# A change to a kernel

A Trainium2 kernel in raw Bass. Each change is traced through the code before it is run; then its result is given, and at the end why.

## The inputs

From the reference program:

~~~python
kernel_name = 'mk_decoder_preln_d1_seqx_r8_6c8fbd'
~~~

The reference program's inputs, by name, type and shape:

~~~text
x: float32 [2, 512, 128]
ctx_1024: float32 [2, 32, 128]
L0_attn_W_qkv: float32 [128, 384]
L0_attn_b_qkv: float32 [384]
L0_attn_W_out: float32 [128, 128]
L0_attn_b_out: float32 [128]
L0_attn_rel_emb_k: float32 [129, 8]
L0_attn_rel_emb_v: float32 [129, 8]
L0_xattn_conv_w: float32 [4, 128, 128]
L0_xattn_conv_b: float32 [128]
L0_ffn_Wq: float32 [128, 128]
L0_ffn_Wk_c: float32 [128, 32]
L0_ffn_Wv_c: float32 [128, 32]
L0_ffn_Wk: float32 [32, 128]
L0_ffn_Wv: float32 [32, 128]
L0_ffn_Wo: float32 [128, 128]
L0_ffn_W_shared_in: float32 [128, 512]
L0_ffn_W_shared_out: float32 [256, 128]
L0_ffn_W1_shared: float32 [128, 512]
L0_ffn_W2_experts: float32 [8, 256, 128]
L0_ffn_Wg_gate: float32 [128, 2]
L0_ffn_We_gate: float32 [128, 8]
L0_ffn_group_bias: float32 [2]
L0_ffn_expert_bias: float32 [8]
L0_ffn_norm1_w: float32 [128]
L0_ffn_norm2_w: float32 [128]
~~~

## The kernel

This version passes the check below. Parts that the changes do not touch are left out, as marked.

~~~python
from contextlib import ExitStack
import concourse.bass as bass
from concourse import mybir
F32 = mybir.dt.float32
BF16 = mybir.dt.bfloat16
ALU = mybir.AluOpType
ACT = mybir.ActivationFunctionType
AX_X = mybir.AxisListType.X
P = 128
B, S, D, H = 2, 512, 128, 16
HD = D // H
NT = B * S // P
IT = S // P
TOK = B * S
R = 64
# ... lines 16 to 28 stand in the diff
LN_EPS, RMS_EPS = 1e-5, 1e-6
Q_SCALE = float(HD) ** -0.5
XW = P // IT
Y_BANKS = ((4, 5, 6), (0, 1, 7))
PAIRS = H // 2
# ... lines 34 to 36 left out
RING = 12
SILU_FIRST = 1
HID_FIRST = 3
CTX, RATE = 32, 4
# ... lines 41 to 50 stand in the diff
def second(u):
    return (1 if side(u) < 0 else 0), IT - 1
def regions(u, jt):
    lo, hi = (jt, jt + 1) if side(u) < 0 else (jt - 1, jt)
    parts = [(max(lo, 0), min(hi, IT - 1), 0), (0, lo - 1, 2), (hi + 1, IT - 1, 1)]
    return [(a, z - a + 1, c) for a, z, c in parts if z >= a]
def relative_plan():
    plan = [(-1, 0, "relk", 0, 0)]
    for n, k in enumerate((0, 1, 2)):
# ... lines 60 to 92 stand in the diff
            return ctx.enter_context(nc.sbuf_tensor(name, shape, dt))
        x = sb("x_sb", [P, NT, D])
        xn = sb("xn", [P, NT, D])
# ... lines 96 to 108 stand in the diff
        rows = sb("rows", [P, 7, D])
        cols = sb("cols", [P, 4])
# ... lines 111 to 115 left out
        std = sb("std", [P, NT])
        rstd = sb("rstd", [P, NT])
# ... lines 118 to 132 stand in the diff
        relk_parts = arena[0:2 * HD, 5120:5888].bitcast(BF16).rearrange("p (s t) -> p s t", s=3)
# ... lines 134 to 140 stand in the diff
        w_2 = wide[:, 1280:3328].rearrange("p (k n) -> p k n", k=2)
# ... lines 142 to 148 stand in the diff
        w_kc, w_vc = spare[:, 1280:1312], spare[:, 1312:1344]
# ... lines 150 to 163 left out
        ps = ctx.enter_context(nc.psum_tensor("ps", [P, 8, 512], F32))
        plan = relative_plan()
        ring, pair = bank_uses(plan)
        def picks_of(k):
            return k // 4, PICK_ORDER[k % 4]
        def col0(u):
            return S * (u // IT) + P * (u % IT)
# ... lines 171 to 181 stand in the diff
            shift_in conv_in memT_psum memT_ready comp_psum comp_ready
# ... lines 183 to 187 left out
            dve pool out_ready out_done""".split()
# ... lines 189 to 195 stand in the diff
                src = bass.AP(t["scr"].tensor, n * P * SLOTS * TOK + e * KR * TOK + c0,
                              [[TOK, KR], [2 * KR * TOK, H // 2], [1, w]])
                eng.dma_start(dst[64 * e:64 * e + KR, :, c0:c0 + w], src).then_inc(sm[op], 16)
# ... lines 199 to 208 left out
        def rope_steps():
            for su in range(-1, 4 * GROUPS + LEAD + 8 + LAG):
                n, it = divmod(su, 4)
# ... lines 212 to 218 left out
        def _(sp):
            for b in range(B):
                sp.dma_start(x[:, IT * b:IT * b + IT, :], t["x"][b].rearrange("(t p) d -> p t d", p=P)).then_inc(sm[ld_x[b]], 16)
            sp.dma_start(ident[:, :], t["ident"]).then_inc(sm["ld_id"], 16)
            sp.dma_start(w_qkv[:, :], t["w_qkv"]).then_inc(sm["ld_wq"], 16)
            sp.dma_start(cols[:, :], t["cols"]).then_inc(sm["ld_wq"], 16)
            sp.dma_start(sel[:, :, :, :], t["sel"]).then_inc(sm["ld_sel"], 16)
# ... lines 226 to 232 stand in the diff
                              (w_k, "w_k"), (w_v, "w_v"), (w_gate[:, 0:NG], "w_gg"), (w_gate[:, NG:], "w_ge")):
                sp.dma_start(dst, t[name]).then_inc(sm["ld_spare"], 16)
# ... lines 235 to 241 stand in the diff
                    sp.dma_start(q_op[KR + k:P:64, :, col0(u):col0(u) + P], neg_mT[:, k, u % 2, :]
                                 ).then_inc(sm[arrived[u % 2]], 16)
            sp.wait_ge(sm["scaled"], NT * PAIRS)
            sp.dma_start(w_in[0], t["w_sin"]).then_inc(sm["ld_wide"], 16)
            sp.dma_start(w_in[1], t["w_1"]).then_inc(sm["ld_wide"], 16)
# ... lines 247 to 265 left out
            for tt in range(NT):
                b, it = divmod(tt, IT)
# ... lines 268 to 271 left out
        def _(pool):
            chain = [0]
            def link(ins):
                chain[0] += 1
                ins.then_inc(sm["pool"], 1)
                pool.wait_ge(sm["pool"], chain[0])
            pool.memset(v_sb[:, :, :, :].rearrange("p t h w -> p (t h w)"), 0.0).then_inc(sm["v_clear"], 1)
            pool.wait_ge(sm["ld_wq"], 32)
            pool.tensor_scalar(w_qkv[:, 0:D], w_qkv[:, 0:D], Q_SCALE, None, ALU.mult).then_inc(sm["wq_ready"], 1)
            pool.tensor_scalar(cols[:, C_BQ:C_BQ + 1], cols[:, C_BQ:C_BQ + 1], Q_SCALE, None, ALU.mult).then_inc(sm["wq_ready"], 1)
            pool.wait_ge(sm["ld_rel"], 32)
            link(pool.tensor_copy(relk_parts[:, 0, :], relk_f))
            link(pool.tensor_tensor(relk_rest, relk_f, relk_parts[:, 0, :], ALU.subtract))
            link(pool.tensor_copy(relk_parts[:, 1, :], relk_rest))
# ... lines 286 to 305 stand in the diff
                               ALU.add).then_inc(sm["xb_ready"], 1)
            pool.wait_ge(sm["ld_spare"], 16 * 14)
            for w, ws in ((w_q, w_qs), (w_k, w_ks)):
                w, ws = (v.rearrange("p (n c) -> p n c", c=2) for v in (w, ws))
# ... lines 310 to 325 stand in the diff
                for slots, part in (((slice(0, 3), slice(0, 3)), (slice(3, 5), 0), (slice(5, 6), slice(1, 2))),
# ... lines 327 to 329 left out
                    pool.dma_start(t["scr"][n][:, slots, S:TOK], src).then_inc(sm[scr], 16)
# ... lines 331 to 336 left out
        def _(act):
            def ln_sqrt(done):
                for b in range(B):
                    act.wait_ge(sm["ln_var"], done + b + 1)
                    half = slice(IT * b, IT * b + IT)
# ... lines 342 to 356 left out
            def emptied(kind, u, n, k=0):
                act.wait_ge(sm["bank_full"], ring[(kind, u, n)] + k + 1)
                return 4 + (ring[(kind, u, n)] + k) % 3
            for kind, u, n in plan:
# ... lines 361 to 366 left out
                if kind == "pick":
                    of_k, two = picks_of(n)
                    for k, p in enumerate(two):
# ... lines 370 to 373 left out
                        else:
                            act.activation(q_op[:, p, u * S:u * S + S].rearrange("r (s i x) -> r i s x", s=IT, i=IT),
                                           ps[:, bank, :].rearrange("r (i s x) -> r i s x", s=IT, i=IT), ACT.Identity
                                           ).then_inc(sm["bank_free"], 1)
                if kind in ("rel_rows", "qk_rows"):
                    k, arrived = ((0, rel_row), (1, qk_row))[kind == "qk_rows"]
                    bank = emptied(kind, u, n)
# ... lines 381 to 390 stand in the diff
                        bank = emptied(kind, u, n, e)
                        if u >= 2:
                            act.wait_ge(sm["scaled"], PAIRS * (u - 1))
                        dst, tiles = ((eb0, IT), (eb1, IT - 1))[which]
                        act.activation(dst[u % 2][:, :, e, :, 16 * xg:16 * xg + 16],
                                       ps[:, bank, 0:16 * PAIRS * tiles].rearrange("y (x a i) -> y a i x", x=16, a=PAIRS), ACT.Exp
                                       ).then_inc(sm["bank_free"], 1)
# ... lines 398 to 425 stand in the diff
            def tile_sqrt(tt):
# ... lines 427 to 447 left out
            def first_part(n, b):
# ... lines 449 to 512 left out
        def _(dve):
            chain = [0]
            def link(ins):
                chain[0] += 1
                ins.then_inc(sm["dve"], 1)
                dve.wait_ge(sm["dve"], chain[0])
            def stats_of(tt):
                return dve.bn_stats(stats[:, tt, :], x[:, tt, :])
            def layernorm(done, left=range(IT)):
# ... lines 522 to 532 left out
                for b in range(B):
                    half = slice(IT * b, IT * b + IT)
# ... lines 535 to 540 left out
            def counted(ins):
                chain[0] += 1
                ins.then_inc(sm["dve"], 1)
                return chain[0]
            for b in range(B):
                cs = slice(b * S, b * S + S)
                done = []
# ... lines 548 to 551 left out
                for n in range(2):
                    dve.wait_ge(sm["dve"], done[n])
                    done.append(counted(dve.tensor_copy(parts[n][:, 1, cs], rest_of[n][b])))
                for n in range(2):
# ... lines 556 to 573 stand in the diff
                            i.then_inc(sm["pair_free"], 1)
# ... lines 575 to 608 stand in the diff
                dve.bn_stats(stats[:, tt, :], x[:, tt, :]).then_inc(sm["bn_done"], 1)
# ... lines 610 to 628 left out
            def rms_out(k, tt):
                dve.wait_ge(sm["rstd_done"], NT * (k + 1) + tt + 1)
                dst, gain, done = ((xn, R_N1, "ln_out"), (shifted, R_N2, "rms_done"))[k]
# ... lines 632 to 784 left out
        def _(pe):
# ... lines 786 to 796 left out
            def values(b):
                for it in range(IT):
                    tt = IT * b + it
                    i = pe.matmul(ps[:, V_BANKS[b], it * P:it * P + P], xnT[:, tt * P:tt * P + P], w_qkv[:, 2 * D:3 * D],
                                  start=True, stop=True)
                i.then_inc(sm["v_psum"], 1)
            values(0)
            def bank_of(kind, u, n, k=0):
                use = ring[(kind, u, n)] + k
                if use >= 3:
                    pe.wait_ge(sm["bank_free"], use - 2)
                return 4 + use % 3
# ... lines 809 to 819 stand in the diff
                    for part in range(3):
                        i = pe.matmul(ps[:, bank, :], sel[0:2 * HD, 3 + part, 0, :], relk_parts[:, part, :], start=(part == 0), stop=(part == 2))
                    i.then_inc(sm["bank_full"], 1)
# ... lines 823 to 825 left out
                if kind == "pick":
                    of_k, two = picks_of(n)
                    pe.wait_ge(sm["split_done"], 2 * u + of_k + 1)
                    into = [bank_of(kind, u, n, k) for k in range(2)]
                    for part in range(3):
                        for bank, p in zip(into, two):
# ... lines 832 to 834 left out
                            if part == 2:
                                i.then_inc(sm["bank_full"], 1)
                if kind == "rel":
# ... lines 838 to 847 stand in the diff
                            i = pe.matmul(ps[:, banks.start + e, j * RELS:j * RELS + RELS], q_op[64 * e:64 * e + KR, 3 * n + j, col0(u):col0(u) + P],
                                          rel_k[64 * e:64 * e + KR, ZERO - R:ZERO + R + 1], start=True, stop=True)
                    i.then_inc(sm["pair_full"], 1)
                if kind == "max":
# ... lines 852 to 857 left out
                    i.then_inc(sm["pair_full"], 1)
                if kind == "rel_rows":
                    if u == 0:
                        pe.wait_ge(sm["idbf_ready"], 1)
# ... lines 862 to 869 stand in the diff
                    if n == 0:
                        pe.wait_ge(sm[rel_row[u % 2]], 16 * (u // 2 + 1))
                    which, xg = divmod(n, 2)
                    it0, tiles = ((0, IT), second(u))[which]
                    delta = (0, side(u))[which]
                    into = [bank_of(kind, u, n, e) for e in range(2)]
                    for xx in range(16):
                        xi = 16 * xg + xx
                        w = P * delta - (XW * (u % IT) + xi) + ZERO
                        c = col0(u) + XW * it0 + xi
                        for e in range(2):
                            i = pe.matmul(ps[:, into[e], xx * PAIRS * tiles:(xx + 1) * PAIRS * tiles], rel_k[64 * e:64 * e + KR + 1, w:w + P],
                                          q_op[64 * e:64 * e + KR + 1, :, c:c + XW * (tiles - 1) + 1:XW], start=True, stop=True)
                            if xx == 15:
                                i.then_inc(sm["bank_full"], 1)
# ... lines 885 to 947 stand in the diff
                    bank = bank_of(kind, u, n)
                    pe.transpose(ps[:, bank, 0:P], xn[:, u, :], ident[:, :]).then_inc(sm["bank_full"], 1)
            pe.wait_ge(sm["bank_free"], ring[("back", NT - 1, 0)] + 1)
# ... lines 951 to 955 left out
            def attn_finish(src, w):
                for tt in range(NT + 2):
                    b, it = divmod(tt, IT)
# ... lines 959 to 1011 left out
            held, freed_n = [], [0]
# ... lines 1013 to 1021 left out
            def pick(n, p):
# ... lines 1023 to 1026 left out
                                  start=(part == 0), stop=(part == 2))
                i.then_inc(sm["ring_full"], 1)
# ... lines 1029 to 1034 stand in the diff
                    pick(1, p)
                    pick(0, p)
                    picked[p] = freed_n[0]
                if su is not None:
                    n, it = divmod(su, 4)
# ... lines 1040 to 1129 left out
def kernel(**inputs):
# ... lines 1131 to 1135 left out
    relk, relv = a["L0_attn_rel_emb_k"], a["L0_attn_rel_emb_v"]
# ... lines 1137 to 1140 left out
    one = lambda r: (np.arange(P) % 64 == r).astype(np.float32)
    sel = np.zeros((P, 6, 2, P), np.float32)
    for r in range(P):
        par, e, d = r // 16 % 2, r // 8 % 2, r % 8
# ... lines 1145 to 1155 stand in the diff
                          a["L0_xattn_conv_b"], a["L0_ffn_norm1_w"], a["L0_ffn_norm2_w"]])),
# ... lines 1157 to 1176 left out
~~~

## The check

Each version is built for the chip and then run in the instruction-level simulator with its race detector on. The run must end, and the outputs must be finite and agree with the reference within bounds. A version can fail by a data race, a semaphore race, a deadlock, NaN or inf, wrong values, a read of memory that it has not written, or a refusal by the build. The simulator fills memory that was never written with NaN and refuses most reads of bytes that still belong to an earlier tile.

## Change 1, to the kernel above

~~~diff
--- before.py
+++ after.py
@@ -16,13 +16,15 @@
 SLOTS = 6
 KR = HD * SLOTS
 KM = KR + 2
+KF = KM + 3 * IT
 Q_PARTS = (0, 1, 2, 0, 0, 1)
 K_PARTS = (0, 0, 0, 1, 2, 1)
 EXT = 512
 ZERO = 255
 VW = HD + 1
-VROW = 7 * VW
-CLASSES = 3 * VW
+VROW = HD + IT
+SLOTS_P = 16
+FIRST_W = 64
 RELS = 2 * R + 1
 DC, HID, NE, NG = 32, 256, 8, 2
 EPG = NE // NG
@@ -41,10 +43,13 @@
 CONV = CTX // RATE
 C_BQ, C_BK, C_ONE_REL, C_ONE_QK = range(4)
 R_BV, R_LO, R_HI, R_BOUT, R_CONV, R_N1, R_N2 = range(7)
-GROUP = 11
+GROUP = 12
 QK_BANKS = ((2, 3), (7, 0))
 V_BANKS = (1, 7)
 PAIR_BANKS = (slice(2, 4), slice(0, 2))
+SCORES_AT = (15, 16, 18, 19, 21, 22, 24, 25)
+BIAS_AT = (8, 11, 14, 17)
+PV_AT = (22, 24, 26, 29)
 PICK_ORDER = ((0, 2), (1, 3), (4, 6), (5, 7))
 def side(u):
     return -1 if u % IT < IT // 2 else 1
@@ -60,33 +65,54 @@
         plan.append((-1, 1 + n, "pick", 0, k))
     for k, t in ((3, 0), (4, 1), (5, 2), (6, 3), (7, 4)):
         plan.append((t, 3, "pick", 0, k))
-    plan.append((2, 4, "v1", 0, 0))
-    for k in range(8):
-        plan.append((5 + k, 3, "pick", 1, k))
-    plan.append((12, 3.5, "zero", 0, 0))
+    for k, t in enumerate((6, 9, 12, 13, 17, 23, 29, 34)):
+        plan.append((t, 3, "pick", 1, k))
+    plan += [(5, 9, "far_ones", 0, 0), (35, 9, "far_ones", 1, 0), (14, 4, "v1", 0, 0), (16, 3.5, "zero", 0, 0)]
     for u in range(NT):
         t = GROUP * u
         plan += [(t + j, 1, "rel", u, j) for j in range(3)]
         plan += [(t + 3 + p, 1, "max", u, p) for p in range(PAIRS)]
-        plan += [(t + 5, 4, "rel_rows", u, 0), (t + 6, 4, "factors", u, 0), (t + 13, 4, "qk_rows", u, 0)]
-        plan += [(t + 8 + q, 5, "bias", u, q) for q in range(4)]
-        plan += [(t + 16 + GROUP * p // PAIRS, 2, "scores", u, p) for p in range(PAIRS)]
-        plan += [(t + 24 + 2 * g, 6, "pv", u, g) for g in range(4)]
-        plan += [(t + 25 + 5 * f, 7, "crel", u, f) for f in range(2)]
-        plan += [(t + 27 + 5 * f, 8, "add", u, f) for f in range(2)]
-        plan += [(t + 33, 9, "ctx", u, 0), (t + 34, 1.5, "fin", u, 0), (t + 37, 9, "back", u, 0)]
+        plan += [(t + 3, 0, "far", u, 0)]
+        plan += [(t + 4, 4, "rel_rows", u, 0), (t + 7, 4, "far_rows", u, 0), (t + 12, 4, "qk_rows", u, 0)]
+        plan += [(t + BIAS_AT[q], 2, "bias", u, q) for q in range(4)]
+        plan += [(t + SCORES_AT[p], 2, "scores", u, p) for p in range(PAIRS)]
+        plan += [(t + PV_AT[g], 6, "pv", u, g) for g in range(4)]
+        plan += [(t + 30, 7, "crel", u, 0), (t + 31, 7, "crel", u, 1)]
+        plan += [(t + 30, 8, "ctx", u, 0), (t + 32, 5, "fin", u, 0), (t + 34, 1.5, "norm", u, 0), (t + 36, 4, "back", u, 0)]
     return [(kind, u, n) for _, _, kind, u, n in sorted(plan, key=lambda x: x[:2])]
 def bank_uses(plan):
-    of_act = {"relk": 1, "pick": 2, "rel_rows": 1, "qk_rows": 1, "bias": 2, "scores": 2, "crel": 1, "back": 1}
-    ring, pair = {}, {}
-    a = 0
+    of_act = {"relk": 1, "pick": 2, "rel_rows": 1, "far_rows": 1, "qk_rows": 1, "bias": 2, "scores": 2, "back": 1}
+    ring, pair, last = {}, {}, {}
+    a = turn = 0
+    held = None
     for step in plan:
-        if step[0] in of_act:
+        kind, u, n = step
+        if kind in of_act:
             ring[step] = a
-            a += of_act[step[0]]
-        if step[0] in ("rel", "max", "fin"):
-            pair[step] = len(pair)
-    return ring, pair
+            a += of_act[kind]
+        if kind in ("rel", "max", "fin"):
+            which = 1 - held if held is not None else turn
+            pair[step] = [len(last), which, None]
+            last[step] = which
+            turn = 1 - which
+        if kind == "crel":
+            if n == 0:
+                held = turn
+            else:
+                pair[step] = [len(last), held, None]
+                last[step] = held
+                turn = 1 - held
+                held = None
+    before = {0: None, 1: None}
+    for step in plan:
+        if step in pair and not (step[0] == "crel"):
+            pair[step][2] = before[pair[step][1]]
+            before[pair[step][1]] = pair[step][0]
+        if step[0] == "crel" and step[2] == 0:
+            done = pair[("crel", step[1], 1)]
+            done[2] = before[done[1]]
+            before[done[1]] = done[0]
+    return ring, {k: tuple(v) for k, v in pair.items()}
 def build(nc, t):
     with ExitStack() as ctx:
         def sb(name, shape, dt=F32):
@@ -96,13 +122,14 @@
         xnT = sb("xnT", [P, TOK])
         q_op = sb("q_op", [P, PAIRS, TOK], BF16)
         k_op = sb("k_op", [P, PAIRS, TOK], BF16)
-        arena = sb("arena", [P, RING * 1024])[:, :]
+        arena = sb("arena", [P, SLOTS_P * 1024])[:, :]
         eb = sb("eb", [P, 2 * 3584])[:, :]
         v_sb = sb("v_sb", [P, NT, H, VROW])
-        rel_v = sb("rel_v", [P, 384 * HD])
+        rel_v = sb("rel_v", [P, 256 * HD])
         rel_k = sb("rel_k", [P, EXT], BF16)
-        ctxT = sb("ctxT", [P, NT, S])
-        crel = sb("crel", [P, 2, H // 2, IT, 8])
+        ctx1 = sb("ctx1", [P, 2, S])
+        crelT = sb("crelT", [P, H, 32])
+        part_sb = sb("part", [P, 2 * 1536])
         sel = sb("sel", [P, 6, 2, P], BF16)
         ident = sb("ident", [P, P])
         ident_bf = sb("ident_bf", [P, P], BF16)
@@ -118,15 +145,21 @@
         m_qk = sb("m_qk", [P, NT, H])
         m_rel = sb("m_rel", [P, NT, H])
         m_rel_bf = sb("m_rel_bf", [P, NT, H], BF16)
-        factor = sb("factor", [P, NT, 2, H])
+        ends = sb("ends", [P, NT, 2, H])
+        far_bf = sb("far_bf", [P, NT, 2, 2, 3, PAIRS], BF16)
+        farT = sb("farT", [2 * 3 * H, 2, P], BF16)
+        far_rest = sb("far_rest", [P, 2, H])
+        far_mask = sb("far_mask", [P, 2, 2, IT])
+        far_t = sb("far_t", [P, H, 2, IT])
+        far_sum = sb("far_sum", [P, H, 2])
+        far_u = sb("far_u", [P, H, 2, HD])
+        num = sb("num", [P, H, HD])
         neg_m = sb("neg_m", [P, NT, H])
         neg_mT = sb("neg_mT", [H, 2, 2, P], BF16)
         rsum = sb("rsum", [P, 2, H])
-        below = sb("below", [P, H, VW])
-        above_ = sb("above", [P, H, VW])
         spare_sb = sb("spare", [P, 2404 + 4])
-        p_ring = arena.rearrange("p (r e t) -> p r e t", r=RING, e=2)
-        parts = [arena[:, 9216 + 1536 * n:10752 + 1536 * n].bitcast(BF16).rearrange("p (s t) -> p s t", s=3) for n in range(2)]
+        p_ring = arena.rearrange("p (r e t) -> p r e t", r=SLOTS_P, e=2)
+        parts = [part_sb[:, 1536 * n:1536 * n + 1536].bitcast(BF16).rearrange("p (s t) -> p s t", s=3) for n in range(2)]
         v_f32 = arena[:, 8192:9216]
         rest_of = [[arena[:, 6144 + 1024 * n + 512 * b:6656 + 1024 * n + 512 * b] for b in range(B)] for n in range(2)]
         relk_f, relk_rest = arena[0:2 * HD, 4096:4608], arena[0:2 * HD, 4608:5120]
@@ -134,7 +167,8 @@
         eb0 = [eb[:, 3584 * n:3584 * n + 2048].rearrange("p (a e i x) -> p a e i x", a=PAIRS, e=2, i=IT) for n in range(2)]
         eb1 = [eb[:, 3584 * n + 2048:3584 * n + 3584].rearrange("p (a e i x) -> p a e i x", a=PAIRS, e=2, i=IT - 1) for n in range(2)]
         f32_of = [arena[:, n * TOK:(n + 1) * TOK] for n in (0, 1)]
-        scratchT = ctxT[:, :, :].rearrange("p a b -> p (a b)")
+        scratchT = arena[:, RING * 1024:SLOTS_P * 1024]
+        ctxT = scratchT.rearrange("p (a b) -> p a b", a=NT)
         wide = eb[:, 0:3328]
         w_in = [wide[:, 512 * n:512 + 512 * n] for n in range(2)]
         w_so = wide[:, 1024:1280].rearrange("p (k o) -> p k o", k=2)
@@ -142,7 +176,7 @@
         w_cT = eb[0:DC, 3328:3584].rearrange("r (n i) -> r n i", n=2)
         w_full = eb[:, 3584:3968].rearrange("i (n o) -> i n o", n=3)
         nm_T = eb[0:2, 4096:5120].bitcast(BF16).rearrange("d (r t) -> d r t", r=4)
-        parts2 = [rel_v[:, 1536 * n:1536 * n + 1536].bitcast(BF16).rearrange("p (s t) -> p s t", s=3) for n in range(2)]
+        parts2 = parts
         spare = spare_sb[:, :]
         cos, sin = spare[:, 0:S], spare[:, S:2 * S]
         w_q, w_o = spare[:, 1024:1152], spare[:, 1152:1280]
@@ -171,11 +205,11 @@
         names = """
             ld_x0 ld_x1 ld_id ld_wq ld_sel ld_rel ld_w ld_wide ld_spare
             ln_var ln_std ln_out bn_done aggr_done rstd_done xT_psum xT_ready
-            wq_ready idbf_ready qk_psum v_psum first_part vf_ready v_clear v_ones v_ready
+            wq_ready idbf_ready qk_psum v_psum first_part vf_ready v_clear v_ones v_ready ones_again ld_mask
             rest_done split_done rel_split relv_ready
-            bank_full bank_free pair_full pair_free rel_top factor_arg factor_ready
-            rel_row0 rel_row1 qk_row0 qk_row1 scaled
-            pv_zero pv_done crel_added ctx_ready ctxn_ready
+            bank_full bank_free pair_full pair_free rel_top far_split
+            rel_row0 rel_row1 qk_row0 qk_row1 far_row0 far_row1 far_one scaled
+            pv_zero pv_done ctx_ready far_sums num_ready ctxn_ready crel_half
             q_split k_split
             ctx_tr rsum_done ctx_norm ctxnT_psum ctxnT_ready y_psum x_added xb_ready
             scr_q1 scr_k1 op_q1 op_k1 ring_full ring_free
@@ -189,7 +223,7 @@
         sm = {n: ctx.enter_context(nc.semaphore(n)) for n in names}
         block = ctx.enter_context(nc.Block())
         ld_x = ("ld_x0", "ld_x1")
-        rel_row, qk_row = ("rel_row0", "rel_row1"), ("qk_row0", "qk_row1")
+        rel_row, qk_row, far_row = ("rel_row0", "rel_row1"), ("qk_row0", "qk_row1"), ("far_row0", "far_row1")
         def read_rows(eng, n, dst, scr, val, op, c0=0, w=TOK):
             eng.wait_ge(sm[scr], val)
             for e in range(2):
@@ -226,7 +260,7 @@
             for u in range(2):
                 sp.dma_start(relk_f[HD * u:HD * u + HD, :], t["relk_ext"]).then_inc(sm["ld_rel"], 16)
             sp.dma_start(rows[:, :, :], bass.AP(t["rows"].tensor, 0, [[0, P], [1, 7 * D]])).then_inc(sm["ld_w"], 16)
-            sp.dma_start(rel_v[:, :], bass.AP(t["relv_ext"].tensor, 0, [[HD, P], [1, 384 * HD]])
+            sp.dma_start(rel_v[:, :], bass.AP(t["relv_ext"].tensor, FIRST_W * HD, [[HD, P], [1, 256 * HD]])
                          ).then_inc(sm["relv_ready"], 16)
             sp.dma_start(w_out[:, :], t["w_out"]).then_inc(sm["ld_w"], 16)
             for dst, name in ((cos, "cos"), (sin, "sin"), (w_q, "w_q"), (w_o, "w_o"), (w_kc, "w_kc"), (w_vc, "w_vc"),
@@ -235,7 +269,21 @@
             sp.dma_start(w_conv, t["w_conv"].rearrange("r i o -> i r o")).then_inc(sm["ld_spare"], 16)
             for dst, name, n in ((b_gate[:, 0:NG], "b_gg", NG), (b_gate[:, NG:], "b_ge", NE), (tri, "tri", 16)):
                 sp.dma_start(dst, bass.AP(t[name].tensor, 0, [[0, P], [1, n]])).then_inc(sm["ld_spare"], 16)
+            sp.dma_start(far_mask[:, :, :, :].rearrange("q s c j -> q (s c j)"), t["far_mask"]).then_inc(sm["ld_mask"], 16)
             for kind, u, n in plan:
+                if kind == "far_ones":
+                    sp.wait_ge(sm["bank_free"], ring[("pick", u, 7)] + 2)
+                    for e in range(2):
+                        sp.dma_start(k_op[64 * e + KM:64 * e + KF, :, u * S:u * S + S], t["far_one"]).then_inc(sm["far_one"], 16)
+                if kind == "far_rows":
+                    sp.wait_ge(sm["bank_free"], ring[(kind, u, n)] + 1)
+                    for jt in range(IT):
+                        for it0, tiles, c in regions(u, jt):
+                            for e in range(2) if c else ():
+                                r0, c0 = 64 * e + KM + 3 * jt, col0(u) + XW * it0
+                                f0 = 48 * (c - 1) + 24 * e
+                                sp.dma_start(q_op[r0:r0 + 3, :, c0:c0 + XW * tiles], farT[f0:f0 + 24, u % 2, XW * it0:XW * (it0 + tiles)]
+                                             ).then_inc(sm[far_row[u % 2]], 16)
                 if kind in ("rel_rows", "qk_rows"):
                     k, arrived = ((0, rel_row), (1, qk_row))[kind == "qk_rows"]
                     sp.wait_ge(sm["bank_free"], ring[(kind, u, n)] + 1)
@@ -286,20 +334,18 @@
             pool.tensor_tensor(relk_parts[:, 2, :], relk_rest, relk_parts[:, 1, :], ALU.subtract).then_inc(sm["rel_split"], 1)
             pool.wait_ge(sm["ld_id"], 16)
             pool.tensor_copy(ident_bf[:, :], ident[:, :]).then_inc(sm["idbf_ready"], 1)
+            pool.wait_ge(sm["v_clear"], 1)
+            for jt in range(IT):
+                pool.memset(v_sb[:, jt:NT:IT, :, HD + jt:HD + jt + 1], 1.0).then_inc(sm["v_ones"], 1)
+            def values(b):
+                pool.wait_ge(sm["vf_ready"], b + 1)
+                row = rows[:, R_BV, :]
+                add = bass.AP(row.tensor, row.offset, [row.ap[0], [0, IT], [HD, H], [1, HD]])
+                pool.tensor_tensor(v_sb[:, IT * b:IT * b + IT, :, 0:HD],
+                                   v_f32[:, S * b:S * b + S].rearrange("p (t h d) -> p t h d", t=IT, d=HD), add, ALU.add
+                                   ).then_inc(sm["v_ready"], 1)
             pool.wait_ge(sm["ld_w"], 32)
-            for r in (R_LO, R_HI):
-                link(pool.tensor_tensor(rows[:, r, :], rows[:, r, :], rows[:, R_BV, :], ALU.add))
-            pool.wait_ge(sm["v_clear"], 1)
-            of_class = v_sb[:, :, :, :].rearrange("p t h w -> p (t h) w")
-            for c in range(3):
-                pool.memset(of_class[:, :, 3 * VW * c + HD:3 * VW * c + VW], 1.0).then_inc(sm["v_ones"], 1)
-            pool.wait_ge(sm["vf_ready"], 2)
-            for c, r in enumerate((R_BV, R_LO, R_HI)):
-                row = rows[:, r, :]
-                add = bass.AP(row.tensor, row.offset, [row.ap[0], [0, NT], [HD, H], [1, HD]])
-                pool.tensor_tensor(v_sb[:, :, :, 3 * VW * c:3 * VW * c + HD],
-                                   v_f32.rearrange("p (t h d) -> p t h d", t=NT, d=HD), add, ALU.add
-                                   ).then_inc(sm["v_ready"], 1)
+            values(0)
             pool.wait_ge(sm["ln_out"], NT)
             b_out = rows[:, R_BOUT, :]
             pool.tensor_tensor(x[:, :, :], x[:, :, :], bass.AP(b_out.tensor, b_out.offset, [b_out.ap[0], [0, NT], [1, D]]),
@@ -310,16 +356,38 @@
                 pool.tensor_scalar(ws[:, :, 0], w[:, :, 1], -1.0, None, ALU.mult).then_inc(sm["swapped_ready"], 1)
                 pool.tensor_copy(ws[:, :, 1], w[:, :, 0]).then_inc(sm["swapped_ready"], 1)
             for kind, u, p in plan:
+                if kind == "v1":
+                    values(1)
+                if kind == "far":
+                    f, m, r, o = ends[:, u, :, :], m_rel_bf[:, u, :], far_rest[:, :, :], far_bf[:, u, :, :, :, :]
+                    by_e = lambda a: a.rearrange("q c (e p) -> q c e p", e=2)
+                    pool.wait_ge(sm["rel_top"], u + 1)
+                    pool.wait_ge(sm["pair_free"], pair[("rel", u, 2)][0] + 1)
+                    link(pool.tensor_tensor(f, f, bass.AP(m.tensor, m.offset, [m.ap[0], [0, 2], [1, H]]), ALU.subtract))
+                    link(pool.tensor_copy(o[:, :, :, 0, :], by_e(f)))
+                    link(pool.tensor_tensor(by_e(r), by_e(f), o[:, :, :, 0, :], ALU.subtract))
+                    link(pool.tensor_copy(o[:, :, :, 1, :], by_e(r)))
+                    pool.tensor_tensor(o[:, :, :, 2, :], by_e(r), o[:, :, :, 1, :], ALU.subtract).then_inc(sm["far_split"], 1)
+                if kind == "fin":
+                    s2, lo = far_sum[:, :, :], rows[:, R_LO, 0:HD]
+                    pool.wait_ge(sm["far_sums"], u + 1)
+                    link(pool.tensor_tensor(far_u[:, :, :, :], bass.AP(s2.tensor, s2.offset, [s2.ap[0], [2, H], [1, 2], [0, HD]]),
+                                            bass.AP(lo.tensor, lo.offset, [lo.ap[0], [0, H], [D, 2], [1, HD]]), ALU.mult))
+                    pool.wait_ge(sm["pair_free"], pair[(kind, u, p)][0] + 1)
+                    link(pool.tensor_tensor(num[:, :, :], num[:, :, :], far_u[:, :, 0, :], ALU.add))
+                    pool.tensor_tensor(num[:, :, :], num[:, :, :], far_u[:, :, 1, :], ALU.add).then_inc(sm["num_ready"], 1)
                 if kind == "scores":
                     n = PAIRS * u + p
                     first, tiles = second(u)
-                    pair_of = arena[:, 1024 * (n % RING):1024 * (n % RING) + 1024]
+                    pair_of = arena[:, 1024 * (n % SLOTS_P):1024 * (n % SLOTS_P) + 1024]
                     beside = (P if side(u) > 0 else XW)
                     on0 = bass.AP(pair_of.tensor, pair_of.offset, [pair_of.ap[0], [512, 2], [P + XW, IT], [1, XW]])
                     on1 = bass.AP(pair_of.tensor, pair_of.offset + beside, [pair_of.ap[0], [512, 2], [P + XW, tiles], [1, XW]])
                     pool.wait_ge(sm["bank_free"], ring[(kind, u, p)] + 2)
                     pool.tensor_tensor(on0, on0, eb0[u % 2][:, p], ALU.mult)
                     pool.tensor_tensor(on1, on1, eb1[u % 2][:, p], ALU.mult).then_inc(sm["scaled"], 1)
+            pool.wait_ge(sm["pv_done"], NT * 4)
+            pool.memset(v_sb[:, :, :, HD:VW], 1.0).then_inc(sm["ones_again"], 1)
             for n in range(2):
                 other_parts(pool, link, n, 1)
             for n, scr in enumerate(("scr_q1", "scr_k1")):
@@ -381,10 +449,11 @@
                     if u >= 2:
                         act.wait_ge(sm[arrived[u % 2]], 16 * (u // 2))
                     act.activation(neg_mT[:, k, u % 2, :], ps[0:H, bank, 0:P], ACT.Identity, scale=-1.0).then_inc(sm["bank_free"], 1)
-                if kind == "factors":
-                    act.wait_ge(sm["factor_arg"], u + 1)
-                    f = factor[:, u, :, :]
-                    act.activation(f, f, ACT.Exp).then_inc(sm["factor_ready"], 1)
+                if kind == "far_rows":
+                    bank = emptied(kind, u, n)
+                    if u >= 2:
+                        act.wait_ge(sm[far_row[u % 2]], 160 * (u // 2))
+                    act.activation(farT[:, u % 2, :], ps[0:2 * 3 * H, bank, 0:P], ACT.Identity).then_inc(sm["bank_free"], 1)
                 if kind == "bias":
                     which, xg = divmod(n, 2)
                     for e in range(2):
@@ -398,28 +467,23 @@
                 if kind == "scores":
                     k = PAIRS * u + n
                     if k == PAIRS:
-                        act.wait_ge(sm["v_ready"], 3)
+                        act.wait_ge(sm["v_ready"], 2)
                     for e in range(2):
                         bank = emptied(kind, u, n, e)
-                        if k >= RING:
-                            v, p = divmod(k - RING, PAIRS)
-                            act.wait_ge(sm["pv_done"], 4 * v + p // 2 + 1)
-                            act.wait_ge(sm["bank_full"], ring[("crel", v, p // 4)] + 1)
-                        act.activation(p_ring[:, k % RING, e, :], ps[:, bank, :], ACT.Exp).then_inc(sm["bank_free"], 1)
-                if kind == "crel":
-                    bank = emptied(kind, u, n)
-                    if u >= 1:
-                        act.wait_ge(sm["crel_added"], 2 * (u - 1) + n + 1)
-                    act.activation(crel[:, n, :, :, :], ps[:, bank, 0:256].rearrange("r (x h i) -> r h i x", x=8, h=8), ACT.Identity
-                                   ).then_inc(sm["bank_free"], 1)
+                        if k >= SLOTS_P:
+                            act.wait_ge(sm["pv_done"], 4 * (u - 2) + n // 2 + 1)
+                            act.wait_ge(sm["pair_full"], pair[("crel", u - 2, 1)][0] + 1)
+                        act.activation(p_ring[:, k % SLOTS_P, e, :], ps[:, bank, :], ACT.Exp).then_inc(sm["bank_free"], 1)
                 if kind == "ctx":
-                    act.wait_ge(sm["crel_added"], 2 * u + 2)
-                    act.activation(ctxT[:, u, :], ps[:, 7, :], ACT.Identity).then_inc(sm["ctx_ready"], 1)
+                    act.wait_ge(sm["pv_done"], 4 * u + 4)
+                    if u >= 2:
+                        act.wait_ge(sm["pair_full"], pair[("fin", u - 2, 0)][0] + 1)
+                    act.activation(ctx1[:, u % 2, :], ps[:, 7, :], ACT.Identity).then_inc(sm["ctx_ready"], 1)
                 if kind == "back":
                     bank = emptied(kind, u, n)
                     b, s = divmod(u, IT)
-                    act.activation(xnT[:, S * b:S * b + S].rearrange("c (i x) -> c i x", i=IT)[:, :, XW * s:XW * s + XW],
-                                   ps[:, bank, 0:P].rearrange("c (i x) -> c i x", i=IT), ACT.Identity).then_inc(sm["bank_free"], 1)
+                    act.activation(xnT[:, S * b:S * b + S].rearrange("c (i s a x) -> c s a i x", i=IT, s=IT, a=4)[:, s],
+                                   ps[:, bank, 0:P].rearrange("c (a i x) -> c a i x", i=IT, a=4), ACT.Identity).then_inc(sm["bank_free"], 1)
             def copy_ctxn(tt):
                 act.wait_ge(sm["ctxnT_psum"], tt + 1)
                 act.activation(xnT[:, tt * P:tt * P + P], ps[:, 2 + tt % 2, 0:P], ACT.Identity).then_inc(sm["ctxnT_ready"], 1)
@@ -556,18 +620,18 @@
                     dve.wait_ge(sm["dve"], done[2 + n])
                     dve.tensor_tensor(parts[n][:, 2, cs], rest_of[n][b], parts[n][:, 1, cs], ALU.subtract).then_inc(sm["split_done"], 1)
             for kind, u, n in plan:
-                if kind in ("rel", "max", "fin"):
-                    k = pair[(kind, u, n)]
-                    banks = PAIR_BANKS[k % 2]
+                if (kind, u, n) in pair:
+                    k, which, _ = pair[(kind, u, n)]
+                    banks = PAIR_BANKS[which]
                     dve.wait_ge(sm["pair_full"], k + 1)
                 if kind == "rel":
                     nh = min(3, PAIRS - 3 * n)
                     found = ps[:, banks, 0:nh * RELS].rearrange("q e (h c) -> q e h c", h=nh)
                     top = m_rel[:, u, :].rearrange("q (e h) -> q e h", e=2)
-                    ends = factor[:, u, :, :].rearrange("q c (e h) -> q e h c", e=2)
+                    far = ends[:, u, :, :].rearrange("q c (e h) -> q e h c", e=2)
                     first = counted(dve.tensor_reduce(top[:, :, 3 * n:3 * n + nh], found, AX_X, ALU.max))
                     for e in range(2):
-                        i = dve.tensor_copy(ends[:, e, 3 * n:3 * n + nh, :], found[:, e, :, 0:RELS:2 * R])
+                        i = dve.tensor_copy(far[:, e, 3 * n:3 * n + nh, :], found[:, e, :, 0:RELS:2 * R])
                         if e == 0:
                             counted(i)
                         else:
@@ -575,34 +639,31 @@
                     if n == 2:
                         dve.wait_ge(sm["dve"], first)
                         dve.tensor_copy(m_rel_bf[:, u, :], m_rel[:, u, :]).then_inc(sm["rel_top"], 1)
-                        dve.wait_ge(sm["rel_top"], u + 1)
-                        dve.wait_ge(sm["pair_free"], k + 1)
-                        f, m = factor[:, u, :, :], m_rel_bf[:, u, :]
-                        dve.tensor_tensor(f, f, bass.AP(m.tensor, m.offset, [m.ap[0], [0, 2], [1, H]]), ALU.subtract
-                                          ).then_inc(sm["factor_arg"], 1)
                 if kind == "max":
                     dve.tensor_reduce(m_qk[:, u, n:H:PAIRS], ps[:, banks, :], AX_X, ALU.max).then_inc(sm["pair_free"], 1)
                 if kind == "zero":
                     dve.wait_ge(sm["vf_ready"], 2)
                     dve.memset(ps[:, 7, :], 0.0).then_inc(sm["pv_zero"], 1)
+                if kind == "crel" and n == 1:
+                    dve.transpose(crelT[:, :, :].rearrange("q h r -> q (h r)"), ps[:, banks.start, :]).then_inc(sm["pair_free"], 1)
                 if kind == "fin":
-                    by_e = lambda a, w: a.rearrange("q (p e r) -> q e p r", e=2, r=w)
-                    got = by_e(ps[:, banks.start, :], 32)
-                    lo, hi = (v[:, :, :].rearrange("q (e p) r -> q e p r", e=2) for v in (below, above_))
-                    fac = lambda c: bass.AP(factor[:, u, c, :].tensor, factor[:, u, c, :].offset,
-                                            [factor[:, u, c, :].ap[0], [PAIRS, 2], [1, PAIRS], [0, VW]])
-                    dve.wait_ge(sm["factor_ready"], u + 1)
-                    one = counted(dve.tensor_tensor(lo, got[:, :, :, VW:2 * VW], fac(0), ALU.mult))
-                    two = counted(dve.tensor_tensor(hi, got[:, :, :, 2 * VW:3 * VW], fac(1), ALU.mult))
+                    got = ps[:, banks.start, :].rearrange("q (h r) -> q h r", r=32)
+                    per_tile, mask = got[:, :, HD:VROW], far_mask[:, u % IT // 2, :, :]
+                    if u == 0:
+                        dve.wait_ge(sm["ld_mask"], 16)
+                    one = counted(dve.tensor_tensor(far_t[:, :, :, :], bass.AP(per_tile.tensor, per_tile.offset, [per_tile.ap[0], [32, H], [0, 2], [1, IT]]),
+                                                    bass.AP(mask.tensor, mask.offset, [mask.ap[0], [0, H], [IT, 2], [1, IT]]), ALU.mult))
+                    counted(dve.tensor_reduce(rsum[:, u % 2, :], per_tile, AX_X, ALU.add))
+                    dve.wait_ge(sm["pair_free"], pair[("crel", u, 1)][0] + 1)
+                    dve.tensor_tensor(num[:, :, :], got[:, :, 0:HD], crelT[:, :, 0:HD], ALU.add).then_inc(sm["pair_free"], 1)
                     dve.wait_ge(sm["dve"], one)
-                    three = counted(dve.tensor_tensor(lo, lo, got[:, :, :, 0:VW], ALU.add))
-                    dve.wait_ge(sm["dve"], three)
-                    dve.tensor_tensor(lo, lo, hi, ALU.add).then_inc(sm["pair_free"], 1)
-                    dve.wait_ge(sm["pair_free"], k + 1)
-                    link(dve.reciprocal(rsum[:, u % 2, :], below[:, :, HD]))
+                    dve.tensor_reduce(far_sum[:, :, :], far_t[:, :, :, :], AX_X, ALU.add).then_inc(sm["far_sums"], 1)
+                if kind == "norm":
                     rs = rsum[:, u % 2, :]
-                    dve.tensor_tensor(by_e(xn[:, u, :], HD), lo[:, :, :, 0:HD],
-                                      bass.AP(rs.tensor, rs.offset, [rs.ap[0], [PAIRS, 2], [1, PAIRS], [0, HD]]), ALU.mult
+                    link(dve.reciprocal(rs, rs))
+                    dve.wait_ge(sm["num_ready"], u + 1)
+                    dve.tensor_tensor(xn[:, u, :].rearrange("q (h d) -> q h d", d=HD), num[:, :, :],
+                                      bass.AP(rs.tensor, rs.offset, [rs.ap[0], [1, H], [0, HD]]), ALU.mult
                                       ).then_inc(sm["ctxn_ready"], 1)
             def ln_stats(tt):
                 dve.wait_ge(sm["x_added"], tt + 1)
@@ -809,11 +870,11 @@
             pe.wait_ge(sm["ld_sel"], 16)
             for kind, u, n in plan:
                 b = u // IT
-                if kind in ("rel", "max", "fin"):
-                    k = pair[(kind, u, n)]
-                    banks = PAIR_BANKS[k % 2]
-                    if k >= 2:
-                        pe.wait_ge(sm["pair_free"], k - 1)
+                if kind in ("rel", "max", "fin", "crel"):
+                    k, which, before = pair[("crel", u, 1) if kind == "crel" else (kind, u, n)]
+                    banks = PAIR_BANKS[which]
+                    if before is not None and not (kind == "crel" and n == 1):
+                        pe.wait_ge(sm["pair_free"], before + 1)
                 if kind == "relk":
                     pe.wait_ge(sm["rel_split"], 1)
                     bank = bank_of(kind, u, n)
@@ -838,10 +899,9 @@
                     nh = min(3, PAIRS - 3 * n)
                     if u % IT == 0:
                         pe.wait_ge(sm["bank_free"], ring[("pick", b, (1, 3, 3)[n])] + 2)
-                    if k == 0:
-                        pe.wait_ge(sm["split_done"], 2)
-                    if k == 1:
-                        pe.wait_ge(sm["split_done"], 4)
+                    if u == 0:
+                        pe.wait_ge(sm["split_done"], (2, 4, 4)[n])
+                    if u == 0 and n == 1:
                         pe.wait_ge(sm["vf_ready"], 1)
                     for j in range(nh):
                         for e in range(2):
@@ -862,8 +922,13 @@
                     pe.wait_ge(sm["rel_top"], u + 1)
                     bank = bank_of(kind, u, n)
                     pe.matmul(ps[0:H, bank, 0:P], m_rel_bf[:, u, :], ident_bf[:, :], start=True, stop=True).then_inc(sm["bank_full"], 1)
+                if kind == "far_rows":
+                    pe.wait_ge(sm["far_split"], u + 1)
+                    bank = bank_of(kind, u, n)
+                    pe.matmul(ps[0:2 * 3 * H, bank, 0:P], far_bf[:, u, :, :, :, :].rearrange("q c e s p -> q (c e s p)"), ident_bf[:, :],
+                              start=True, stop=True).then_inc(sm["bank_full"], 1)
                 if kind == "qk_rows":
-                    pe.wait_ge(sm["pair_free"], pair[("max", u, PAIRS - 1)] + 1)
+                    pe.wait_ge(sm["pair_free"], pair[("max", u, PAIRS - 1)][0] + 1)
                     bank = bank_of(kind, u, n)
                     pe.transpose(ps[0:H, bank, 0:P], m_qk[:, u, :], ident[:, :]).then_inc(sm["bank_full"], 1)
                 if kind == "bias":
@@ -885,63 +950,53 @@
                 if kind == "scores":
                     if n == 0:
                         pe.wait_ge(sm[qk_row[u % 2]], 16 * (u // 2 + 1))
+                        pe.wait_ge(sm[far_row[u % 2]], 160 * (u // 2 + 1))
+                        pe.wait_ge(sm["far_one"], 32 * (b + 1))
                     into = [bank_of(kind, u, n, e) for e in range(2)]
                     for jt in range(IT):
                         for e in range(2):
-                            i = pe.matmul(ps[:, into[e], jt * P:jt * P + P], k_op[64 * e:64 * e + KM, n, b * S + jt * P:b * S + jt * P + P],
-                                          q_op[64 * e:64 * e + KM, n, col0(u):col0(u) + P], start=True, stop=True)
+                            i = pe.matmul(ps[:, into[e], jt * P:jt * P + P], k_op[64 * e:64 * e + KF, n, b * S + jt * P:b * S + jt * P + P],
+                                          q_op[64 * e:64 * e + KF, n, col0(u):col0(u) + P], start=True, stop=True)
                             if jt == IT - 1:
                                 i.then_inc(sm["bank_full"], 1)
                 if kind == "pv":
                     if u == 0 and n == 0:
                         pe.wait_ge(sm["pv_zero"], 1)
-                        pe.wait_ge(sm["v_ready"], 3)
-                        pe.wait_ge(sm["v_ones"], 3)
+                        pe.wait_ge(sm["v_ready"], 2)
+                        pe.wait_ge(sm["v_ones"], IT)
                     if u >= 1 and n == 0:
                         pe.wait_ge(sm["ctx_ready"], u)
                     pe.wait_ge(sm["scaled"], PAIRS * u + 2 * n + 2)
                     for jt in range(IT):
-                        for it0, tiles, c in regions(u, jt):
-                            for hh in range(4):
-                                a, e = divmod(hh, 2)
-                                slot = (PAIRS * u + 2 * n + a) % RING
-                                i = pe.matmul(ps[32 * hh:32 * hh + CLASSES, 7, n * P + XW * it0:n * P + XW * (it0 + tiles)],
-                                              v_sb[:, IT * b + jt, 4 * n + hh, 2 * VW * c:2 * VW * c + CLASSES],
-                                              p_ring[:, slot, e, jt * P + XW * it0:jt * P + XW * (it0 + tiles)],
-                                              start=(n == 0 and jt == 0 and c == 0), stop=False, skip_group_check=True)
+                        for hh in range(4):
+                            a, e = divmod(hh, 2)
+                            i = pe.matmul(ps[32 * hh:32 * hh + VROW, 7, n * P:n * P + P], v_sb[:, IT * b + jt, 4 * n + hh, :],
+                                          p_ring[:, (PAIRS * u + 2 * n + a) % SLOTS_P, e, jt * P:jt * P + P],
+                                          start=(n == 0 and jt == 0), stop=False, skip_group_check=True)
                     i.then_inc(sm["pv_done"], 1)
                 if kind == "crel":
                     if u == 0 and n == 0:
                         pe.wait_ge(sm["relv_ready"], 16)
-                    pe.wait_ge(sm["scaled"], PAIRS * u + 4 * n + 4)
-                    bank = bank_of(kind, u, n)
-                    base = 1024 * ((PAIRS * u + 4 * n) % RING)
-                    for xx in range(8):
+                    pe.wait_ge(sm["scaled"], PAIRS * u + PAIRS)
+                    base = 1024 * (PAIRS * u % SLOTS_P)
+                    for xx in range(4 * n, 4 * n + 4):
                         for which in range(2):
                             it0, tiles = ((0, IT), second(u))[which]
                             delta = (0, side(u))[which]
                             for xg in range(4):
                                 xi = 8 * xg + xx
-                                w = P * delta - (XW * (u % IT) + xi) + ZERO
+                                w = P * delta - (XW * (u % IT) + xi) + ZERO - FIRST_W
                                 rhs = bass.AP(arena.tensor, arena.offset + base + (P + XW) * it0 + P * delta + xi,
-                                              [arena.ap[0], [512, 8], [P + XW, tiles]])
-                                out = ps[32 * xg:32 * xg + HD, bank, 32 * xx:32 * xx + 32].rearrange("d (h i) -> d h i", h=8)
-                                i = pe.matmul(out[:, :, it0:it0 + tiles], rel_v[:, w * HD:(w + 1) * HD], rhs,
+                                              [arena.ap[0], [512, H], [P + XW, tiles]])
+                                out = ps[32 * xg:32 * xg + HD, banks.start, :].rearrange("d (h i x) -> d h i x", h=H, i=IT)
+                                i = pe.matmul(out[:, :, it0:it0 + tiles, xx], rel_v[:, w * HD:(w + 1) * HD], rhs,
                                               start=(which == 0), stop=(which == 1), skip_group_check=True)
-                    i.then_inc(sm["bank_full"], 1)
-                if kind == "add":
-                    pe.wait_ge(sm["bank_free"], ring[("crel", u, n)] + 1)
-                    for h in range(8 * n, 8 * n + 8):
-                        for xg in range(4):
-                            g, hh = divmod(h, 4)
-                            into = ps[32 * hh:32 * hh + HD, 7, g * P:g * P + P].rearrange("d (i x) -> d i x", i=IT)
-                            i = pe.matmul(into[:, :, 8 * xg:8 * xg + 8], ident[:, 32 * xg:32 * xg + HD],
-                                          crel[:, n, h % 8, :, :], start=False, stop=True, skip_group_check=True)
-                    i.then_inc(sm["crel_added"], 1)
+                    i.then_inc(sm["pair_full" if n == 1 else "crel_half"], 1)
                 if kind == "fin":
                     pe.wait_ge(sm["ctx_ready"], u + 1)
                     for g in range(4):
-                        i = pe.transpose(ps[:, banks.start, g * P:g * P + P], ctxT[:, u, g * P:g * P + P], ident[:, :])
+                        turned = ctx1[:, u % 2, g * P:g * P + P].rearrange("r (i a x) -> r a i x", i=IT, a=4)
+                        i = pe.matmul(ps[:, banks.start, g * P:g * P + P], turned, ident[:, :], start=True, stop=True, is_transpose=True)
                     i.then_inc(sm["pair_full"], 1)
                 if kind == "back":
                     pe.wait_ge(sm["ctxn_ready"], u + 1)
@@ -1029,6 +1084,7 @@
             pe.wait_ge(sm["q_split"], 1)
             pe.wait_ge(sm["k_split"], 1)
             pe.wait_ge(sm["v2_ready"], 2)
+            pe.wait_ge(sm["ones_again"], 1)
             picked, scored = {}, {}
             for picks, su, m, v, k in rope_steps():
                 for p in picks:
@@ -1145,11 +1201,21 @@
         for n, of_slot in enumerate((Q_PARTS, K_PARTS)):
             for slot, part in enumerate(of_slot):
                 sel[r, 3 * n + part, par, 64 * e + HD * slot + d] = 1.0
+    far_one, far_mask = np.zeros((3 * IT, PAIRS, S), np.float32), np.zeros((P, 2, 2, IT), np.float32)
+    for jt in range(IT):
+        far_one[3 * jt:3 * jt + 3, :, P * jt:P * jt + P] = 1.0
+        for half in range(2):
+            for it0, tiles, c in regions(2 * half, jt):
+                for it in range(it0, it0 + tiles):
+                    if c:
+                        far_mask[np.arange(P) // 8 % IT == it, half, c - 1, jt] = 1.0
     arrays = {
         "x": a["x"],
         "w_qkv": a["L0_attn_W_qkv"],
         "w_out": a["L0_attn_W_out"],
         "ident": np.eye(P, dtype=np.float32),
+        "far_one": far_one.astype(ml_dtypes.bfloat16),
+        "far_mask": far_mask.reshape(P, -1),
         "sel": sel.astype(ml_dtypes.bfloat16),
         "cols": np.ascontiguousarray(np.stack([bqkv[:D], bqkv[D:2 * D], one(KR), one(KR + 1)], 1)),
         "rows": np.ascontiguousarray(np.stack([bqkv[2 * D:], np.tile(relv[0], H), np.tile(relv[2 * R], H), a["L0_attn_b_out"],
~~~

### Trace

1. Hunks in order.
- Constants: `KF`, `VROW = HD + IT` (12), `SLOTS_P = 16`, `FIRST_W`, `GROUP = 12`, and explicit step tables.
- Plan: new far, far_ones, far_rows and norm; factors and add go. `bank_uses` gives each pair step a count, a side and a predecessor.
- Buffers: arena grows to 16 slots; `part_sb`, `ctx1`, `crelT`, `ends`, far buffers and `num` are new; `scratchT` and `ctxT` move into arena; `parts2` becomes `parts`.
- Semaphores: new far, num, ones_again, ld_mask and crel_half.
- SP: shifted `rel_v` load, `far_mask`, and DMAs into rows `KM..KF` of `k_op` and `q_op`.
- Pool: ones per key tile, values per batch, three-way far split, `num` additions, `ones_again`.
- ACT: far_rows copy, 16-slot ring, ctx to `ctx1`, reordered back.
- DVE: crel transpose, new fin, separate norm.
- PE: far_rows, KF-row scores, one pv matmul per key tile, crel in a pair bank, fin through a permuted transpose.
- Host: `far_one`, `far_mask`.

2. Space. Float columns: arena +4096, v_sb 8064 to 1536 (-6528), rel_v -1024, ctxT to ctx1 -3072, part +3072, far buffers and num about +1100, below/above -288. The total shrinks.

3. Far rows. Do the extra contraction rows fit and start at zero? KM = 50, KF = 62, inside each 64-row half. The picked copy writes all rows `q_op[:, p, ...]`, and `sel` puts its ones below row 48, so rows 50 to 61 of `q_op` begin at zero. For side -1, regions with c nonzero number 1, 2, 1, 1 over jt; for side +1, 1, 1, 2, 1. Five regions times two halves times 16 is 160, the awaited count. Source row 48(c-1)+24e+8s+p matches `(c e s p)`. ACT waits `far_row >= 160 * (u // 2)` before rewriting `farT`, so in-flight DMAs of one parity never mix. The far_ones wait names pick 7 of the batch, at plan time 4 for batch 0 and 34 for batch 1, both earlier than the step.

4. rel_v window. The smallest w is -128 - 63 + 255 - 64 = 0; the largest is 128 - 64 + 255 - 64 = 255. Both lie in 256 columns. The load ends at (64+127+256)*8 = 3576 elements, below the old load's end.

5. P ring. Slots of unit u start at 0 or 8, so crel's `[512, H]` run of 8192 floats is contiguous. For k >= 16, ACT waits pv_done for u-2 and pair_full for crel (u-2, 1), the last reader. Slot 8 overlays `v_f32`, and k == 8 waits v_ready 2. `parts` no longer lies under the ring, so late picks of batch 1 keep their operands.

6. Pair banks. At crel n = 0 a side is held until n = 1, and intervening max steps take the other side. PE increments pair_full once at n = 1, and DVE drains once, in index order. The predecessor is set at n = 0, where the first write occurs, and PE waits for it there. The order closes, and no wait points forward in the plan.

7. PSUM accumulation. In crel, for each xx the four start matmuls hit four quadrants, then the four second ones add; the next xx clears bits only of finished columns. This is safe under the Trainium skill's PSUM page on has_written bits. Rows 8 to 31 of each quadrant hold old max scores, which were written and land in unread `crelT` columns. In pv, start at n = 0, jt = 0 clears the whole bank in that quadrant, so n = 1 to 3 first overwrite, then add. Rows 12 to 31 keep the zeros of the memset. The group never gets stop=True, but the PSUM page gives last_mm no observable effect, and the check is skipped.

8. Layout. fin yields partition 32a+8i+x; the block transpose of crel yields 32xg+8i+xx, the same. The mask uses q // 8 % 4 = i. back writes (i s a x). Heads are 2p+e throughout, while the far split uses e*8+p, consistent with `m_rel`. Values agree.

9. Pool and num. `far_u` waits far_sums; num waits pair_free of fin; norm's multiply waits num_ready. Rewriting `num` in fin (u+1) follows norm (u): PE waits `ctxn_ready` in back (u) before it raises the `pair_full` that DVE waits for in fin (u+1). `ones_again` waits pv_done 32, and PE waits for it before the second attention. The later users of `scratchT` are in omitted lines.

10. rsum. Who orders the sum before norm reads it? fin issues `one = counted(tensor_tensor(far_t ...))`, then `counted(dve.tensor_reduce(rsum[:, u % 2, :], ...))`, whose count one+1 is discarded. The later `dve.wait_ge(sm["dve"], one)` stops one short. norm begins `link(dve.reciprocal(rs, rs))`; link waits after its instruction, and the num_ready wait also comes after. The removed code had `dve.wait_ge(sm["pair_free"], k + 1)` before the reciprocal.

11. Does another wait cover it? For u = 0 to 5, max p = 6 and 7 of unit u+2 fall between (32,5) and (34,1.5). p = 7 returns to fin's side, so PE waits for fin's pair_free before that pair_full, and DVE's wait orders the sum. For u = 6, fin is at 104 and norm at 106; unit 8 does not exist, and unit 7's offsets 20 to 22 hold scores and pv only. For u = 7, fin is at 116 and norm at 118, with nothing between. The DVE stream there is rsum reduce, num, wait one, far_sum reduce, reciprocal of rsum. No wait after the reduce depends on it.

12. Weight. The Trainium skill's VectorE page says the drain does not make a same-engine read-after-write safe and that a semaphore is needed, though one intervening op also cured it in measurement; two stand here, so numbers would likely survive. A race detector that orders by semaphores would still report it. The other DVE dependences examined carry explicit waits, including `first` in rel, which has two copies in between.

13. Forecast: banks, layout, counts and slots close. The uncovered `rsum` read in norm of units 6 and 7 is the one open dependence, so a data race on VectorE is the likeliest first failure. A pass remains possible if in-order completion is credited.

Verdict before the run: it fails with a data race (chance of passing: 42 in 100).

### Result

The version was refused by the build.

~~~text
AssertionError: matmul: the stationary operand (lhsT) lowers to [[1024, 128], [8, 4], [32, 4], [1, 8]], which must be a [K, M] pattern with exactly one free dimension (got 4 dims including the partition dim); slice or rearrange lhsT so its free dims merge (the compiler back end: "RHS AP can only have one free dimension")
  line 1240, in kernel: build(nc, t)
  line 845, in build: @block.tensor
  line 999, in _: i = pe.matmul(ps[:, banks.start, g * P:g * P + P], turned, ident[:, :], start=True, stop=True, is_transpose=True)
~~~

## Trying a fix

The build refuses the stationary operand of the matmul in fin. `turned` views 128 columns of `ctx1`, a buffer with 1024 floats per partition, as `r a i x`: a steps 8, i steps 32, x steps 1, hence `[8, 4], [32, 4], [1, 8]` after the partition pair. These three free dimensions cannot merge, and the stationary operand may have only one. The line `turned = ...` set it off. The permutation is still needed, because `crelT` and `far_mask` use partition 32a+8i+x. A repair must place the columns in that order before PE reads them. The ACT copy into `ctx1` is the place: four copies, one per group, with three free dimensions each, leave a contiguous slice for `pe.transpose`. Of the other printed stationary operands, `far_bf`, `v_sb` and `rel_v` each merge to one free dimension.

~~~diff
--- before.py
+++ after.py
@@ -479,5 +479,8 @@
                     if u >= 2:
                         act.wait_ge(sm["pair_full"], pair[("fin", u - 2, 0)][0] + 1)
-                    act.activation(ctx1[:, u % 2, :], ps[:, 7, :], ACT.Identity).then_inc(sm["ctx_ready"], 1)
+                    for g in range(4):
+                        i = act.activation(ctx1[:, u % 2, g * P:g * P + P].rearrange("r (a i x) -> r a i x", i=IT, a=4),
+                                           ps[:, 7, g * P:g * P + P].rearrange("r (i a x) -> r a i x", i=IT, a=4), ACT.Identity)
+                    i.then_inc(sm["ctx_ready"], 1)
                 if kind == "back":
                     bank = emptied(kind, u, n)
@@ -996,6 +999,5 @@
                     pe.wait_ge(sm["ctx_ready"], u + 1)
                     for g in range(4):
-                        turned = ctx1[:, u % 2, g * P:g * P + P].rearrange("r (i a x) -> r a i x", i=IT, a=4)
-                        i = pe.matmul(ps[:, banks.start, g * P:g * P + P], turned, ident[:, :], start=True, stop=True, is_transpose=True)
+                        i = pe.transpose(ps[:, banks.start, g * P:g * P + P], ctx1[:, u % 2, g * P:g * P + P], ident[:, :])
                     i.then_inc(sm["pair_full"], 1)
                 if kind == "back":
~~~

The stationary slice is now contiguous, and the copy gives it the same a, i, x order, so fin keeps its layout. `ctx_ready` still rises once per unit, on the last of four in-order ACT copies, and both waits before them remain. No space is added. The refusal hid the run itself: the `rsum` read that step 10 left uncovered is untouched and may now show as a race, which holds the odds near even. Chance of passing: 45 in 100.

The patched version read memory that it had not written, or went out of bounds.

~~~text
RuntimeError: Attempt to read data for sbuf tensor eb (id: 12) accessed memory that's partially uninitialized
~~~

### A second try, on top of the first

The first fault is gone: the version builds and runs, and a fault that the refusal hid now shows. The message names `eb`, but no instruction. In the plan loops Pool alone reads it, through `eb0` and `eb1`. `BIAS_AT` puts bias 3 at t+17, while `SCORES_AT` puts scores 0 and 1 at t+15 and t+16. Bias 3 writes columns 16 to 31 of each `eb1` tile. Pool waits only for the scores' own `bank_free` count, which ACT reaches before bias 3, so `on1` reads half of `eb1` unwritten. The change to the step tables set this off. Pool's wait must cover bias 3 too; that holds for any table. The same slip, a read that no wait orders after its write, stands at `rsum` in step 10: `one` must take the second count.

~~~diff
--- before.py
+++ after.py
@@ -384,5 +384,5 @@
                     on0 = bass.AP(pair_of.tensor, pair_of.offset, [pair_of.ap[0], [512, 2], [P + XW, IT], [1, XW]])
                     on1 = bass.AP(pair_of.tensor, pair_of.offset + beside, [pair_of.ap[0], [512, 2], [P + XW, tiles], [1, XW]])
-                    pool.wait_ge(sm["bank_free"], ring[(kind, u, p)] + 2)
+                    pool.wait_ge(sm["bank_free"], max(ring[(kind, u, p)], ring[("bias", u, 3)]) + 2)
                     pool.tensor_tensor(on0, on0, eb0[u % 2][:, p], ALU.mult)
                     pool.tensor_tensor(on1, on1, eb1[u % 2][:, p], ALU.mult).then_inc(sm["scaled"], 1)
@@ -657,5 +657,5 @@
                     one = counted(dve.tensor_tensor(far_t[:, :, :, :], bass.AP(per_tile.tensor, per_tile.offset, [per_tile.ap[0], [32, H], [0, 2], [1, IT]]),
                                                     bass.AP(mask.tensor, mask.offset, [mask.ap[0], [0, H], [IT, 2], [1, IT]]), ALU.mult))
-                    counted(dve.tensor_reduce(rsum[:, u % 2, :], per_tile, AX_X, ALU.add))
+                    one = counted(dve.tensor_reduce(rsum[:, u % 2, :], per_tile, AX_X, ALU.add))
                     dve.wait_ge(sm["pair_free"], pair[("crel", u, 1)][0] + 1)
                     dve.tensor_tensor(num[:, :, :], got[:, :, 0:HD], crelT[:, :, 0:HD], ALU.add).then_inc(sm["pair_free"], 1)
~~~

ACT raises `bank_free` in plan order, so the larger of the two counts covers all four bias steps of the unit. No cycle arises: up to t+17, PE and ACT need from Pool only work that stands before scores 0 of that unit, and bias waits on `scaled` of unit u-2 at the latest. The wait on `one` now orders both `far_t` and `rsum`. A fault in the left-out second attention, whose `ctxT` now lies in the arena, remains possible. Chance of passing: 74 in 100.

The patched version passed the check.

The run confirms that copying in permuted order clears the refusal and that the version ends with right values in the simulator; it was not run on a chip. No run tested the `rsum` hunk alone. The two patches together cure both faults shown and give up the scaling of scores 0 and 1 before bias 3. Said of the patched wait, "that holds for any table" is too wide: bias 3 must be the last of the unit's bias steps, and placed after that unit's first `pv` it would deadlock. A last entry of `BIAS_AT` no later than the first entry of `SCORES_AT` would also do; no run tried it.

## Why change 1 failed

Two faults showed here. The first breaks a rule that the build's message gives, quoting the compiler back end: a stationary operand is a [K, M] pattern with one free dimension. Neighbouring dimensions with counts above 1, as here, merge only where the outer step equals the inner step times the inner count. Before the change, `fin` passed a plain slice of `ctxT` to `pe.transpose`, which satisfies this.

The second fault showed once the build went through. A wait on an in-order counter does not cover the steps counted after its value. Before the change, the bias steps stood at t+8 to t+11 and the first `scores` step at t+16, so the count of any `scores` step included all four bias steps. The new tables put bias 3 after two `scores` steps, and that protection was gone. In units 0 and 1 the missed half was never written. From unit 2 on it can hold the values of unit u-2, which are finite and wrong, so only the first two units can show the fault as an unwritten read.

On a chip. The build refuses this version, so no program exists and nothing reaches a chip.

The trace in hindsight. Step 8 stopped short. It followed the values of `turned` ("fin yields partition 32a+8i+x") and step 1 named the "permuted transpose", but neither asked whether a stationary operand may carry that pattern. Step 3's `far_bf` operand was not examined for this either; it covers a contiguous 96-element block per `u` and merges.

Step 9 went through Pool's waits without comparing `BIAS_AT` with `SCORES_AT`. So step 13 is false where it calls the `rsum` read the one open dependence: `eb1` was open too.

The `rsum` finding of steps 10 and 11 was never put to a run. The build refused the failing version, and the run after the first patch stopped at `eb`. The patched version closes the gap, because `one` now takes the count of the `rsum` sum and the wait before the `far_sum` reduction covers it. Its pass does not show whether the check would have reported that read.

To carry over. When a change gives a matmul or transpose a rearranged stationary operand, write its steps and counts and check that the free dimensions merge into one, before checking the values it would produce. When it reorders the steps of a plan, check for each reader that its waits still cover every step that writes its operands.
